# A change to a kernel

A Trainium2 kernel in Tile for eight cores. Each change is traced through the code before it is run; then its result is given, and at the end why.

## The kernel

This version passes the check below. Parts that the changes do not touch are left out, as marked.

~~~python
import concourse.bass as bass
import concourse.tile as tile
from concourse import mybir
from concourse.libnrt import PhysicalAddress, get_dma_mask_from_physical, logical_to_physical_core_id
BF = mybir.dt.bfloat16
F32 = mybir.dt.float32
U16 = mybir.dt.uint16
OP = mybir.AluOpType
AF = mybir.ActivationFunctionType
AX = mybir.AxisListType
ET = mybir.EngineType
PS = bass.MemoryType.PSUM
GROUPS = [list(range(8))]
I_DIM = 2752
NEL = I_DIM * 1024
EPS = 1e-5
KB = 1024
def input_shard_spec():
    eight = ("core_a", "core_b", "hbm")
    return {
        "x": (eight, None),
        "cond_128": (eight, None),
        "L0_ffn_w_gate": (eight, None),
        "L0_ffn_w_up": (eight, None),
    }
def kernel(tc: tile.TileContext, ins: dict, outs: list) -> None:
    nc = tc.nc
    out = outs[0]
    x, cond = ins["x"], ins["cond_128"]
    w_gate, w_up, w_down = ins["L0_ffn_w_gate"], ins["L0_ffn_w_up"], ins["L0_ffn_w_down"]
    with (
        tc.tile_pool(name="keep", bufs=1) as keep,
        tc.tile_pool(name="big", bufs=1) as big,
        tc.tile_pool(name="psgu", bufs=2, space=PS) as psgu,
        tc.tile_pool(name="pstr", bufs=3, space=PS) as pstr,
        tc.tile_pool(name="pssm", bufs=1, space=PS) as pssm,
        tc.tile_pool(name="dram", bufs=1, space=bass.MemoryType.DRAM) as dram,
        tc.manual_schedule(engines={ET.PE, ET.DVE, ET.Activation, ET.SP, ET.Pool}),
    ):
        inter = keep.tile([128, 22, 512], BF, name="inter")
        x_sb = keep.tile([128, 4, 1024], BF, name="x_sb")
        identb = keep.tile([128, 128], BF, name="identb")
        thr = keep.tile([128, 2], F32, name="thr")
        thrd = keep.tile([128, 2], F32, name="thrd")
        scal = keep.tile([128, 4], F32, name="scal")
        sumg_all = keep.tile([128, 8, 4], BF, name="sumg_all")
        meet_all = keep.tile([1, 8, 2], F32, name="meet_all")
        met = keep.tile([1, 16], F32, name="met")
        sumd_all = keep.tile([128, 8, 8], BF, name="sumd_all")
        OFF_D = 64 * KB + 22528
        OFF_K = 138 * KB + 512
        OFF_S = 167 * KB + 512
        stD = big.tile([128, 22, 128], BF, name="stD", offset=OFF_S)
        hT = big.tile([128, 8, 512], BF, name="hT", offset=OFF_K)
        stA = [big.tile([128, 2, 8, 128], BF, name=f"stA{t}", offset=OFF_K + (8 + 4 * t) * KB) for t in range(2)]
        gts = [big.tile([128, 2, 512], BF, name=f"gt{i}", offset=OFF_K + (16 + 2 * i) * KB) for i in range(3)]
        uqs = [big.tile([128, 2, 512], BF, name=f"uq{i}", offset=OFF_K + (22 + 2 * i) * KB) for i in range(2)]
        stR = big.tile([128, 2, 8, 88], BF, name="stR", offset=OFF_K + 26 * KB)
        Ag = [big.tile([128, 8, 1, 4, 128], BF, name=f"Ag{i}", offset=8 * KB * i) for i in range(2)]
        Au = big.tile([128, 8, 1, 8, 128], BF, name="Au", offset=16 * KB)
        A1 = big.tile([128, 8, 2, 8, 128], BF, name="A1", offset=32 * KB)
        R1 = big.tile([128, 8, 2, 8, 88], BF, name="R1", offset=64 * KB)
        off = OFF_D
        def early(shape, dt, name):
            nonlocal off
            t = big.tile(shape, dt, name=name, offset=off)
            n = 1
            for s in shape[1:]:
                n *= s
            n *= 4 if dt == F32 else 2
            off += (n + 31) // 32 * 32
            return t
        natD = early([128, I_DIM], BF, "natD")
        natDr = early([128, 704], BF, "natDr")
        abd = early([128, 688], BF, "abd")
# ... lines 76 to 80 left out
        natDt = big.tile([128, 22, 4, 32], BF, name="natDt", offset=off)
# ... lines 82 to 106 left out
        OFF_W = 108 * KB
        Tt = big.tile([128, 4, 4, 256], BF, name="Tt", offset=OFF_W)
        Sb = [big.tile([128, 4, 4, 128], BF, name=f"Sb{i}", offset=OFF_W + 8 * KB + 4 * KB * i) for i in range(3)]
        Fb = [
            [big.tile([128, 256], F32, name=f"F{i}{v}", offset=OFF_W + 20 * KB + 4 * KB * i + KB * v) for v in range(4)]
            for i in range(2)
        ]
        def allgather(cc, k, dst, src, pat):
            inc = cc.remote_dma_broadcast_einops(dst[:], src[:], remote_sem=cc.sems[k], repeat=pat)
            cc.wait_inc(cc.sems[k], inc, acquire=[dst[:]])
        def quant(ap, n, th):
            nc.vector.tensor_scalar(out=ta[:, 0:n], in0=ap, scalar1=-1.0, scalar2=th, op0=OP.mult, op1=OP.is_gt)
            nc.vector.tensor_scalar(out=tb[:, 0:n], in0=ap, scalar1=th, scalar2=None, op0=OP.is_gt)
            nc.vector.tensor_tensor(out=ap, in0=tb[:, 0:n], in1=ta[:, 0:n], op=OP.subtract)
        def transposes(blocks, pt=None, o=0):
            if pt is None:
                pt = pstr.tile([128, 1024], BF, name="tr")
            for ap, kk, wd in blocks:
                nc.tensor.transpose(pt[0:wd, o : o + kk], ap, identb[0:kk, 0:kk])
                o += kk
            return pt
        def own_transposes(nat, t, k0=0, k1=8, pt=None):
            return transposes([(nat[:, t, k * 128 : k * 128 + 128], 128, 128) for k in range(k0, k1)], pt, k0 * 128)
        def rest_transposes(j):
            rst = rstU if j else rstG
            return transposes([(rst[:, k * 128 : k * 128 + 128], 88, 128) for k in range(8)])
        nab = 0
        def absb(src, p, n, dst=None):
            nonlocal nab
            if dst is None:
                dst = ab[nab]
                nab += 1
            nc.vector.tensor_scalar(
                out=dst[0:p, 0:n].bitcast(U16), in0=src.bitcast(U16), scalar1=0x7FFF, scalar2=None, op0=OP.bitwise_and
            )
            return dst
        def colsum(out_ap, src, p, n, first, last):
            cs = [(o, min(128, n - o)) for o in range(0, n, 128)]
            cs.insert(1, cs.pop())
            for i, (o, w) in enumerate(cs):
                nc.tensor.matmul(
                    out_ap[0:w],
                    lhsT=src[0:p, o : o + w],
                    rhs=oneb[0:p, :],
                    start=first and i == 0,
                    stop=last and i == len(cs) - 1,
                )
        with (
            tc.collective(
                replica_groups=GROUPS, shared_outs=[sumg_all[:], Ag[0][:], Ag[1][:], Au[:], A1[:], R1[:], sumd_all[:]], sems=7
            ) as cc,
        ):
            def col(ap):
                return ap.rearrange("(p o) -> p o", o=1)
            nc.vector.memset(warm[:], 0.0)
            nc.vector.memset(ones1[:], 1.0)
            wn = lambda w: w[0:256, :].rearrange("(t p) h -> p t h", p=128)
            nc.sync.dma_start(out=natG[:, 0, :], in_=wn(w_gate)[:, 0, :])
            nc.scalar.dma_start(out=condn[:], in_=cond[:, :])
            nc.sync.dma_start(out=W0b[:], in_=ins["L0_cond_W0"][:, :])
            nc.scalar.dma_start(out=bcol[:, 0:1], in_=col(ins["L0_cond_b0"][:]))
            nc.scalar.dma_start(out=bcol[:, 1:2], in_=col(ins["L0_cond_b1"][:]))
            nc.scalar.activation(out=gel[:], in_=ones1[:], func=AF.Gelu)
            nc.sync.dma_start(out=W1b[:], in_=ins["L0_cond_W1"][:, :])
            nc.sync.dma_start(out=natG[:, 1, :], in_=wn(w_gate)[:, 1, :])
            nc.sync.dma_start(out=b2b[:], in_=ins["L0_cond_b2"][:].rearrange("(o k) -> o k", o=1))
            nc.sync.dma_start(out=rstG[:], in_=w_gate[256:344, :])
            for t in range(2):
                nc.sync.dma_start(out=natU[:, t, :], in_=wn(w_up)[:, t, :])
            nc.sync.dma_start(out=rstU[:], in_=w_up[256:344, :])
            wsrc = ins["L0_cond_weight"][:, :, :, :].rearrange("k o i u -> (k o) (i u)").rearrange("(c p) i -> p c i", p=128)
            nc.sync.dma_start(out=wk[:], in_=wsrc)
            nc.sync.dma_start(out=bk[:], in_=ins["L0_cond_bias_k"][:, :])
            xsrc = x[:, :, :].rearrange("b i h -> (b i) h").rearrange("(m p) h -> p m h", p=128)
            for q in range(2):
                nc.sync.dma_start(out=x_sb[:, :, q * 512 : q * 512 + 512], in_=xsrc[:, :, q * 512 : q * 512 + 512])
            nc.gpsimd.dma_start(out=W2b[:], in_=ins["L0_cond_W2"][:, :])
            nc.gpsimd.memset(identf[:], 0.0)
            nc.gpsimd.affine_select(
                out=identf[:], in_=identf[:], compare_op=OP.not_equal, fill=1.0, base=0, pattern=[[-1, 128]], channel_multiplier=1
            )
            pid_dve = nc.vector.partition_id()
            nc.vector.memset(oneb[:], 1.0)
            nc.vector.memset(oned[:], 1.0)
            nc.vector.memset(row0[:], 0.0)
            for e in range(2):
                nc.vector.memset(row0[64 * e : 64 * e + 1, :], 1.0)
            nc.vector.tensor_copy(out=identb[:], in_=identf[:])
            nc.vector.tensor_add(out=id2[:], in0=identf[:, 0:64], in1=identf[:, 64:128])
            nc.gpsimd.tensor_copy(out=id2e[:], in_=id2[:].unsqueeze(2).broadcast_to([128, 64, 8]))
            pid_pe = nc.tensor.partition_id()
            pwm = psgu.tile([128, 512], F32, name="pg")
            def busy(n, w=512):
                for _ in range(n):
                    nc.tensor.matmul(pwm[:, 0:w], lhsT=warm[:, 0:128], rhs=warm[:, 0:w], start=True, stop=True)
            W1 = early([128, 128], F32, "W1")
            W2 = early([128, 8], F32, "W2")
# ... lines 204 to 208 left out
            pc = pssm.tile([128, 8], BF, name="sm")
# ... lines 210 to 213 left out
            p0 = pssm.tile([128, 8], F32, name="sm")
# ... lines 215 to 220 left out
            p1 = pssm.tile([128, 8], F32, name="sm")
# ... lines 222 to 227 left out
            p2 = pssm.tile([8, 8], F32, name="sm")
# ... lines 229 to 241 left out
            pq = psgu.tile([128, 2], F32, name="pu")
# ... lines 243 to 251 left out
            pa = pssm.tile([128, 5, 8], F32, name="sm")
# ... lines 253 to 266 left out
            Rc = early([128, 4, 64, 8], BF, "Rc")
            def rc(eng, c, b1=8):
                eng.tensor_tensor(
                    out=Rc[:, c, :, 0:b1],
                    in0=id2e[:, :, 0:b1],
                    in1=attb[:, c, 0:b1].unsqueeze(1).broadcast_to([128, 64, b1]),
                    op=OP.mult,
                )
# ... lines 275 to 284 left out
            ptu1 = own_transposes(natU, 1)
            colsum(pq[:, 1:2], aU1, 128, 1024, False, False)
            colsum(pq[:, 1:2], aUr, 88, 1024, False, True)
            for dst in (acc[:], acc2[:, 0:2]):
                nc.scalar.activation(out=dst, in_=pq[:], func=AF.Copy, scale=0.5 / NEL, bias=0.5 * EPS / 1024)
            nc.gpsimd.tensor_tensor(out=acc2[:, 2:4], in0=acc[:], in1=acc2[:, 0:2], op=OP.subtract)
            allgather(cc, 0, sumg_all, acc2, "R p f -> S p R f")
            pbB = psgu.tile([128, 512], F32, name="pg")
            for b in range(8):
                nc.tensor.matmul(
                    pbB[:, b * 64 : b * 64 + 64],
                    lhsT=attT[:, b : b + 1].broadcast_to([8, 128]),
                    rhs=bk[:],
                    start=b == 0,
                    stop=b == 7,
                )
            agbB = early([128, 512], BF, "agbB")
            nc.scalar.copy(out=agbB[:], in_=pbB[:])
            nc.vector.tensor_copy(out=stR[:, 0, :, :], in_=ptr[0][:, 0:704].rearrange("p (a b) -> p a b", a=8))
            pid_pool = nc.gpsimd.partition_id()
            for n in range(2):
                row = nc.gpsimd.snap(pid_pool * 64 + n * 512)
                nc.gpsimd.dma_start(out=natD[64 * n : 64 * n + 64, :], in_=w_down[bass.ds(row, 64), :])
            pw = [psgu.tile([128, 4, 64], F32, name="pu"), pssm.tile([128, 4, 64], F32, name="sm")]
            order = (0, 2, 1, 3)
            for i, c in enumerate(order):
                for e in range(2):
                    nc.tensor.matmul(
                        pw[e][64 * e : 64 * e + 64, :, :],
                        lhsT=wk[:, c, :],
                        rhs=Rc[:, c, :, :].rearrange("p o (m e) -> p e m o", e=2)[:, e, :, :],
                        start=i == 0,
                        stop=i == 3,
                    )
            ptr.append(rest_transposes(1))
            nc.scalar.copy(out=aw[0:64, :, :], in_=pw[0][0:64, :, :])
            nc.scalar.copy(out=stA[0][:, 1, :, :], in_=ptu0[:].rearrange("p (a b) -> p a b", a=8))
            nc.vector.tensor_copy(out=aw[64:128, :, :], in_=pw[1][64:128, :, :])
            halves = [(t, j, k0) for t in range(2) for j in range(2) for k0 in (0, 4)]
            def cmp(i, buf, sign):
                if i < 8:
                    t, j, k0 = halves[i]
                    nc.vector.tensor_scalar(
                        out=buf[:, i % 2 * 512 : i % 2 * 512 + 512],
                        in0=stA[t][:, j, k0 : k0 + 4, :].rearrange("p a b -> p (a b)"),
                        scalar1=sign,
                        scalar2=thr[:, j : j + 1],
                        op0=OP.mult,
                        op1=OP.is_gt,
                    )
# ... lines 335 to 354 left out
            def hmat(q, on_act):
                if q == 3:
                    ph = [pool.tile([128, 2, 4, 64], F32, name=n) for pool, n in ((pstr, "tr"), (pssm, "sm"))]
                else:
                    ph = [psgu.tile([128, 2, 4, 64], F32, name=n) for n in ("pg", "pu")]
# ... lines 360 to 380 left out
                def evacuate(on, kks=(0, 1)):
                    for e in range(2):
# ... lines 383 to 386 left out
                        for kk in kks:
# ... lines 388 to 391 left out
                            else:
                                nc.vector.tensor_tensor(
                                    out=dst[:, kk, :, :], in0=ph[e][:, kk, :, :], in1=agv[:, :, e, :], op=OP.add
                                )
                return evacuate
            ACT, DVE, MIX = (True, True), (False, False), (False, True)
# ... lines 398 to 400 left out
            psb = pssm.tile([128, 32], F32, name="sm")
            nc.tensor.matmul(psb[:], lhsT=oneb[:].broadcast_to([128, 128]), rhs=sumg_all[:].rearrange("p r f -> p (r f)"), start=True, stop=True)
            nc.vector.tensor_reduce(out=thr[:], in_=psb[:].rearrange("p (x f) -> p f x", f=2), axis=AX.X, op=OP.add)
            ev(nc.vector, (1,))
            hmat(1, (ACT, ACT))(nc.scalar)
# ... lines 406 to 408 left out
            B21, B22 = (hT[:, 4:8, n * 256 : n * 256 + 256] for n in range(2))
            sub = lambda eng, o, x0, x1: eng.tensor_tensor(out=o, in0=x0, in1=x1, op=OP.subtract)
            ev = hmat(3, (ACT, MIX))
            own_quant(0)
            allgather(cc, 1, Ag[0], stA[0][:, 0:1, 0:4, :], "R p a b c -> S p R a b c")
            own_quant(1, lambda: ev(nc.vector))
            ev(nc.scalar)
            nc.scalar.copy(out=stA[1][:, 1, :, :], in_=ptu1[:].rearrange("p (a b) -> p a b", a=8))
            nc.scalar.copy(out=stR[:, 1, :, :], in_=ptr[1][:, 0:704].rearrange("p (a b) -> p a b", a=8))
            allgather(cc, 6, Ag[1], stA[0][:, 0:1, 4:8, :], "R p a b c -> S p R a b c")
            for k in (0, 2):
                sub(nc.gpsimd, T1[:, k : k + 2], B12[:, k : k + 2], B11[:, k : k + 2])
            own_quant(2)
            own_quant(3)
            allgather(cc, 2, Au, stA[0][:, 1:2, :, :], "R p a b c -> S p R a b c")
            for k in (0, 2):
                sub(nc.gpsimd, T3[:, k : k + 2], B22[:, k : k + 2], B12[:, k : k + 2])
            hTf = [hT[:, k, :] for k in range(8)]
            def gate(lg):
                pg = psgu.tile([128, 512], F32, name="pg")
                for k in range(8):
                    nc.tensor.matmul(pg[:], lhsT=lg(k), rhs=hTf[k], start=k == 0, stop=k == 7)
                gs = keep.tile([128, 512], BF, name="gs", bufs=2)
                nc.scalar.copy(out=gs[:], in_=pg[:])
                return gs
            def up(lu):
                pu = psgu.tile([128, 512], F32, name="pu")
                for k in range(8):
                    nc.tensor.matmul(pu[:], lhsT=lu(k), rhs=hTf[k], start=k == 0, stop=k == 7)
                return pu
            def glu(dst, pu, gs):
                nc.vector.tensor_tensor(out=dst, in0=pu[:], in1=gs[:], op=OP.mult)
            def own_glu(t, pu, gs):
                us = keep.tile([128, 512], BF, name="us")
                nc.scalar.copy(out=us[:], in_=pu[:])
                nc.gpsimd.tensor_tensor(out=own_dst(t), in0=us[:], in1=gs[:], op=OP.mult)
            def own_dst(t):
                sv = nc.gpsimd.snap(pid_pool % 8)
                return inter[:, bass.ds(sv * 2 + t, 1), :].rearrange("p a b -> p (a b)")
            gs0 = gate(lambda k: stA[0][:, 0, k, :])
            pu0 = up(lambda k: stA[0][:, 1, k, :])
            own_glu(0, pu0, gs0)
            nc.vector.memset(stD[64:128, 21, :], 0.0)
            nc.gpsimd.memset(inter[64:128, 21, :], 0.0)
            own_quant(4)
            own_quant(5)
            own_quant(6)
            own_quant(7)
            allgather(cc, 3, A1, stA[1], "R p a b c -> S p R a b c")
            sub(nc.vector, T2, B22, T1)
            gs1 = gate(lambda k: stA[1][:, 0, k, :])
            def rest_quant(j):
                quant(stR[:, j, :, :].rearrange("p a b -> p (a b)"), 704, thr[:, j : j + 1])
                if j:
                    allgather(cc, 4, R1, stR, "R p a b c -> S p R a b c")
            def down_blocks(i):
                if i < 4:
                    nc.vector.transpose(
                        out=natDt[:, 4 * i : 4 * i + 4, :, :].rearrange("p (r u) q o -> p r (u q o)", u=2),
                        in_=natD[:].rearrange("p (r i) -> p r i", r=8)[:, 2 * i : 2 * i + 2, 0:256],
                    )
                else:
                    nc.vector.transpose(
                        out=natDt[:, 16:22, :, :].rearrange("p c q o -> p (c q o)")[:, 0:704], in_=natDr[:]
                    )
            def down_move():
                for pb in range(4):
                    for q in range(4):
                        c = 22 if q < 2 else 21
                        nc.sync.dma_start(
                            out=stD[32 * q : 32 * q + 32, 0:c, 32 * pb : 32 * pb + 32],
                            in_=natDt[32 * pb : 32 * pb + 32, 0:c, q, :],
                        )
            def down_abs(i):
                cols = slice(i * 688, i * 688 + 688)
                nc.scalar.activation(out=abd[:], in_=natD[:, cols], func=AF.Abs, accum_out=accd[:, i : i + 1])
            def down_exchange():
                nc.gpsimd.tensor_copy(out=sumd_mine[:, 0:4], in_=accd[:])
                nc.gpsimd.tensor_tensor(out=sumd_mine[:, 4:8], in0=accd[:], in1=sumd_mine[:, 0:4], op=OP.subtract)
                allgather(cc, 5, sumd_all, sumd_mine, "R p f -> S p R f")
            def down_scale():
                psb2 = pssm.tile([128, 64], F32, name="sm")
# ... lines 491 to 496 left out
                )
                nc.vector.tensor_reduce(out=thrd[:, 1:2], in_=psb2[:], axis=AX.X, op=OP.add)
                nc.vector.tensor_scalar(
                    out=thrd[:, 0:1], in0=thrd[:, 1:2], scalar1=0.5 / NEL, scalar2=0.5 * EPS, op0=OP.mult, op1=OP.add
                )
            def down_quant(c0, c1):
                quant(stD[:, c0:c1, :].rearrange("p a b -> p (a b)"), (c1 - c0) * 128, thrd[:, 0:1])
            def scales():
                ts = nc.vector.tensor_scalar
                ts(out=scal[:, 0:2], in0=thr[:, 0:2], scalar1=2.0, scalar2=-EPS, op0=OP.mult, op1=OP.add)
                ts(out=scal[:, 2:3], in0=thrd[:, 0:1], scalar1=2.0, scalar2=-EPS, op0=OP.mult, op1=OP.add)
                nc.vector.tensor_tensor(out=scal[:, 3:4], in0=scal[:, 0:1], in1=scal[:, 1:2], op=OP.mult)
                nc.vector.tensor_tensor(out=scal[:, 3:4], in0=scal[:, 3:4], in1=scal[:, 2:3], op=OP.mult)
            R2 = big.tile([128, 8, 1408], BF, name="R2", offset=0)
            def relayout(eng, k, j):
                cp = eng.copy if eng is nc.scalar else eng.tensor_copy
                if j == 0:
                    cp(out=R2[:, k, 0:704].rearrange("p (r i) -> p r i", r=8), in_=R1[:, :, 0, k, :])
                else:
                    cp(out=R2[:, k, 768:1384].rearrange("p (r i) -> p r i", r=7), in_=R1[:, 0:7, 1, k, :])
            def relayout_last(i):
                if i == 0:
                    nc.gpsimd.tensor_copy(out=R2[:, :, 1384:1408], in_=R1[:, 7, 1, :, 0:24])
                else:
                    nc.gpsimd.tensor_copy(out=R2[:, :, 704:768], in_=R1[:, 7, 1, :, 24:88])
            ids = {}
            def ident(eng, pid, j):
                if (eng, j) not in ids:
                    ids[eng, j] = eng.snap((pid + j) % 8)
                return ids[eng, j]
            class Task:
                def __init__(self, up_, blocks=None, r2=None, gt=None, dst=None, after=None):
                    self.a, self.after = None, after
                    self.up, self.blocks, self.r2, self.gt, self.dst = up_, blocks, r2, gt, dst
                def lw(self, i, k):
                    if self.r2 is not None:
                        return R2[:, k, self.r2[i] : self.r2[i] + 128]
                    buf, j, q = self.blocks[i]
                    if j is None:
                        return buf(slice(k, k + 1)).rearrange("p a b -> p (a b)")
                    sp = ident(nc.tensor, pid_pe, j)
                    if isinstance(buf, list):
                        buf, k = buf[k // 4], k % 4
                    return buf[:, bass.ds(sp, 1), q, k, :].rearrange("p a b -> p (a b)")
                def A(self, eng, pid, i, h):
                    if self.r2 is not None:
                        return R2[:, 4 * h : 4 * h + 4, self.r2[i] : self.r2[i] + 128]
                    buf, j, q = self.blocks[i]
                    if j is None:
                        return buf(slice(4 * h, 4 * h + 4))
                    sv = ident(eng, pid, j)
                    if isinstance(buf, list):
                        buf, h = buf[h], 0
                    return buf[:, bass.ds(sv, 1), q, 4 * h : 4 * h + 4, :].rearrange("p a k b -> p (a k) b")
            tasks = []
            def add_pair(gb, ub, dst, at=None):
                gt = keep.tile([128, 2, 512], BF, name="gt", bufs=3) if False else None
                g = Task(False, *gb)
                u = Task(True, *ub, gt=g, dst=dst)
                return g, u
            def slot_dst(j, t):
                def f(eng, pid, c0, c1):
                    sv = ident(eng, pid, j)
                    return inter[:, bass.ds(sv * 2 + t, 1), c0:c1].rearrange("p a b -> p (a b)")
                return f
            def fix_dst(c):
                return lambda eng, pid, c0, c1: inter[:, c, c0:c1]
            r2_at = lambda i: (i * 128, i * 128 + 128)
            prs = []
# ... lines 566 to 582 left out
            def mixed_after(t):
                gm = keep.tile([128, 512], BF, name="us")
                nc.gpsimd.tensor_tensor(out=own_dst(1), in0=t.q[:, 0, :], in1=gs1[:], op=OP.mult)
                nc.scalar.copy(out=gm[0:64, :], in_=t.q[64:128, 1, :])
                nc.gpsimd.tensor_tensor(out=inter[0:64, 21, :], in0=t.q[0:64, 1, :], in1=gm[0:64, :], op=OP.mult)
# ... lines 588 to 592 left out
            def prep(n):
                if n >= len(tasks):
                    return
                t = tasks[n]
                S = t.S = Sb[n % 3]
                S1, S2, S3, S4 = (S[:, i, :, :] for i in range(4))
                v, g = (nc.vector, pid_dve), (nc.gpsimd, pid_pool)
                sub(nc.gpsimd, S3, t.A(*g, 0, 0), t.A(*g, 1, 0))
                nc.vector.tensor_tensor(out=S1, in0=t.A(*v, 1, 0), in1=t.A(*v, 1, 1), op=OP.add)
                sub(nc.vector, S2, S1, t.A(*v, 0, 0))
                sub(nc.vector, S4, t.A(*v, 0, 1), S2)
            rl = [(k, j) for k in range(8) for j in range(2)]
            sides = []
            def side():
                if sides:
                    relayout(nc.scalar, *sides.pop(0))
            def prod(ps, lw, rhs, start=False):
                for k in range(4):
                    nc.tensor.matmul(
                        ps[:], lhsT=lw(k), rhs=rhs[:, k, :], start=start and k == 0, stop=k == 3, skip_group_check=not start
                    )
            def gated(t, i):
                nc.gpsimd.tensor_tensor(
                    out=t.dst[i](nc.gpsimd, pid_pool, 0, 512), in0=t.q[:, i, :], in1=t.gt.q[:, i, :], op=OP.mult
                )
            def finish(t):
                prod(t.b, lambda k: t.lw(1, 4 + k), T4)
                p1 = t.F[0]
                add = lambda o, x0, x1: nc.vector.tensor_tensor(out=o, in0=x0, in1=x1, op=OP.add)
                add(t.q[:, 1, 0:256], t.b[:], p1[:])
                if t.up:
                    gated(t, 1)
                if t.after:
                    t.after(t)
            nq = [0, 0]
            def first(n):
                t = tasks[n]
                t.a = pstr.tile([128, 256], F32, name="tr") if n == 1 else psgu.tile([128, 256], F32, name="pg")
                t.F = Fb[n % 2]
                prod(t.a, lambda k: t.lw(0, k), B11, start=True)
                nc.scalar.copy(out=t.F[0][:], in_=t.a[:])
            def run(n):
                t = tasks[n]
                S = t.S
                sw = lambda i: lambda k: S[:, i, k, :]
                add = lambda o, x0, x1: nc.vector.tensor_tensor(out=o, in0=x0, in1=x1, op=OP.add)
                if t.a is None:
                    first(n)
                a = t.a
                c = psgu.tile([128, 256], F32, name="pu")
                t.q = (uqs[nq[1] % 2] if t.up else gts[nq[0] % 3])
                nq[t.up] += 1
                p1, p5, V, Q = t.F
                def P3():
                    prod(a, lambda k: t.lw(0, 4 + k), B21)
                    nc.scalar.copy(out=t.q[:, 0, 0:256], in_=a[:])
                def P5():
                    prod(c, sw(0), T1, start=True)
                    nc.scalar.copy(out=p5[:], in_=c[:])
                    side()
                if n == 0:
                    first(1)
                    P3()
                    P5()
                t.b = pstr.tile([128, 256], F32, name="tr")
                side()
                prod(t.b, sw(1), T2, start=True)
                add(V[:], t.b[:], p1[:])
                if n:
                    P5()
                nc.gpsimd.tensor_tensor(out=Q[:], in0=p1[:], in1=p5[:], op=OP.add)
                if n not in (0, 1, 4):
                    prep(n + 2)
                if n == 1:
                    prep(2)
                if n:
                    P3()
                    finish(tasks[n - 1])
                prod(c, sw(3), B22)
                add(t.q[:, 0, 256:512], c[:], V[:])
                if t.up:
                    gated(t, 0)
                side()
                side()
                prod(t.b, sw(2), T3)
                add(t.q[:, 1, 256:512], t.b[:], Q[:])
                if n == 0:
                    sub(nc.vector, T4, B21, T2)
                if n in (1, 4):
                    prep(n + 2)
            prep(0)
            prep(1)
            def step(n):
                run(n)
                if n == 1:
                    nc.gpsimd.tensor_copy(
                        out=natDr[:].rearrange("p (r i) -> p r i", r=8),
                        in_=natD[:].rearrange("p (r i) -> p r i", r=8)[:, :, 256:344],
                    )
                if n in (2, 3):
                    rest_quant(n - 2)
                if n < 4:
                    down_abs(n)
                for i, at_ in enumerate((1, 4, 5, 5, 6)):
                    if n == at_:
                        down_blocks(i)
# ... lines 699 to 704 left out
                    down_move()
                if 10 <= n < 13:
                    c = (0, 8, 15, 22)
                    down_quant(c[n - 10], c[n - 9])
                if n == 7:
                    sides.extend(rl)
                if n in (8, 10):
                    relayout_last(n // 10)
            for n in range(13):
                step(n)
        D = big.tile([128, 8, 22, 128], BF, name="D", offset=64 * KB)
        Sd = big.tile([128, 4, 11, 256], BF, name="Sd", offset=22 * KB)
        Td = [
            big.tile([128, 8, 11, 64], BF, name=f"Td{i}", offset=at * KB) for i, at in enumerate((44, 0, 116, 11))
        ]
        p3a, xv, xpa, p1a = (big.tile([128, 512], F32, name=f"dn{i}", offset=(108 + 2 * i) * KB) for i in range(4))
        p1s = [p1a, big.tile([128, 512], F32, name="p1b", offset=56 * KB)]
        p3s = [p3a, big.tile([128, 512], F32, name="p3b", offset=60 * KB)]
        xps = [xpa, big.tile([128, 512], F32, name="xpb", offset=114 * KB)]
        bs = [big.tile([128, 512], F32, name=f"bs{m}", offset=(110 - 2 * m) * KB) for m in range(2)]
        Tj = [big.tile([128, 4, 5, 64], BF, name=f"Tj{i}", offset=at) for i, at in enumerate((60 * KB, 11 * KB, 135 * KB + 512, 14 * KB))]
        Sj = [big.tile([128, 5, 128], BF, name=f"Sj{i}", offset=OFF_K + 24 * KB + 1280 * i) for i in range(4)]
        Yj = big.tile([128, 4, 64], BF, name="Yj", offset=62 * KB + 512)
        p1j, p5j, Vj, Qj = (
            big.tile([128, 256], F32, name=f"fj{i}", offset=at) for i, at in enumerate((112 * KB, 58 * KB, 59 * KB, 55 * KB))
        )
        o = big.tile([128, 4, 1024], BF, name="o", offset=127 * KB + 512)
        dst = out[:, :, :].rearrange("b i h -> (b i) h").rearrange("(r m p) h -> m p r h", r=8, p=128)
        half = [(0, 256), (256, 256)]
        parts = [[(0, 512)], half]
        pieces = [(0, 0, 0, 512), (1, 0, 0, 512), (0, 1, 0, 512), (2, 1, 0, 512), (2, 0, 0, 512)]
        for mm, n in ((1, 1), (3, 1), (3, 0)):
            pieces += [(mm, n, c0, w) for c0, w in half]
        at = {i: OFF_K + 8 * KB * (i - 2) for i in range(2, 5)}
        at.update({i: (64 + 4 * (i - 5)) * KB for i in range(5, 11)})
        allo = {}
        def landing(i0, i1, more=()):
            for i in range(i0, i1):
                w = pieces[i][3]
                if i in at:
                    allo[i] = big.tile([128, 8, w], BF, name=f"allo{i}", offset=at[i])
                else:
                    allo[i] = dram.tile([128, 8, w], BF, name=f"allo{i}")
            return tc.collective(
                replica_groups=GROUPS, shared_outs=[allo[i][:] for i in range(i0, i1)] + [t[:] for t in more], sems=i1 - i0 + len(more)
            )
        with (
            tc.collective(replica_groups=GROUPS, shared_outs=[D[:]], sems=1) as cc,
        ):
            allgather(cc, 0, D, stD, "R p a b -> S p R a b")
            def down_S(c0, c1):
                S1, S2, S3, S4 = (Sd[:, i, c0:c1, :] for i in range(4))
                A11, A21 = (inter[:, c0:c1, i * 256 : i * 256 + 256] for i in range(2))
                A12, A22 = (inter[:, 11 + c0 : 11 + c1, i * 256 : i * 256 + 256] for i in range(2))
                nc.vector.tensor_tensor(out=S1, in0=A21, in1=A22, op=OP.add)
                sub(nc.vector, S2, S1, A11)
                sub(nc.vector, S3, A11, A21)
                sub(nc.vector, S4, A12, S2)
            J11, J12 = (D[:, 4 * n : 4 * n + 4, 11:16, 0:64] for n in range(2))
            J21, J22 = (D[:, 4 * n : 4 * n + 4, 16:21, 0:64] for n in range(2))
            Tj1, Tj2, Tj3, Tj4 = (t[:] for t in Tj)
            for n in range(13, 20):
                run(n)
                if 15 <= n < 19:
                    down_S(*((0, 1), (1, 2), (2, 4), (4, 6))[n - 15])
            sub(nc.gpsimd, Tj1, J12, J11)
            p1_first = psgu.tile([128, 512], F32, name="pg")
            def P1_chunks(c0, c1):
                for c in range(c0, c1):
                    nc.tensor.matmul(
                        p1_first[:], lhsT=inter[:, c, 0:128], rhs=D[:, :, c, 0:64], start=c == 0, stop=c == 10
                    )
            P1_chunks(0, 4)
            finish(tasks[-1])
            P1_chunks(4, 11)
            sub(nc.gpsimd, Tj3, J22, J12)
            X11, X21 = (inter[:, 11:16, t : t + 128] for t in (0, 128))
            X12, X22 = (inter[:, 16:21, t : t + 128] for t in (0, 128))
            Sj1, Sj2, Sj3, Sj4 = (t[:] for t in Sj)
            sub(nc.gpsimd, Yj[:], D[:, 0:4, 21, 0:64], D[:, 4:8, 21, 0:64])
            B11, B12 = (D[:, :, 0:11, 64 * n : 64 * n + 64] for n in range(2))
            B21, B22 = (D[:, :, 11:22, 64 * n : 64 * n + 64] for n in range(2))
            T1, T2, T3, T4 = (t[:] for t in Td)
            e11, e12 = (stD[:, 0:11, 64 * n : 64 * n + 64] for n in range(2))
            e21, e22 = (stD[:, 11:22, 64 * n : 64 * n + 64] for n in range(2))
            sub(nc.vector, e11, e12, e11)
            sub(nc.vector, e12, e22, e12)
            sub(nc.vector, e22, e22, e11)
            sub(nc.vector, e21, e21, e22)
            own_T = (e11, e22, e12, e21)
            q = tasks[-1].q
            nc.vector.tensor_tensor(out=inter[:, 20, :], in0=q[:, 1, :], in1=q[:, 0, :], op=OP.mult)
            nc.vector.tensor_tensor(out=Sj1, in0=X21, in1=X22, op=OP.add)
            sub(nc.vector, Sj2, Sj1, X11)
            sub(nc.vector, Sj3, X11, X21)
            sub(nc.vector, Sj4, X12, Sj2)
            sub(nc.vector, Tj2, J22, Tj1)
            sub(nc.vector, Tj4, J21, Tj2)
        with landing(0, 5, (meet_all, *Td)) as cc:
            inc_T = {}
            for i in (1, 0, 2, 3):
                inc_T[i] = cc.remote_dma_broadcast_einops(
                    Td[i][:], own_T[i], remote_sem=cc.sems[6 + i], repeat="R p a b -> S p R a b"
                )
            def arrived(i):
                cc.wait_inc(cc.sems[6 + i], inc_T[i], acquire=[Td[i][:]])
            cc_of = [(cc, i) for i in range(5)]
            def dprod(ps, lw, rhs, c0, w, start=False):
                s0 = c0 // 64
                for c in range(11):
                    nc.tensor.matmul(
                        ps[:],
                        lhsT=lw(c),
                        rhs=rhs[:, s0 : s0 + w // 64, c, :],
                        start=start and c == 0,
                        stop=c == 10,
                        skip_group_check=not start,
                    )
            def scaled_add(x, y, out_):
                nc.vector.scalar_tensor_tensor(
                    out=out_, in0=x, scalar=scal[:, 3:4], in1=y, op0=OP.mult, op1=OP.add
                )
            sent = 0
            def send(*parts_):
                m, n, c0, w = pieces[sent]
                o0 = n * 512 + c0
                for ps, base in parts_:
                    scaled_add(ps, base, o[:, m, o0 : o0 + w // len(parts_)])
                    o0 += w // len(parts_)
                sent_from_o()
            def sent_from_o():
                nonlocal sent
                m, n, c0, w = pieces[sent]
                cols = slice(n * 512 + c0, n * 512 + c0 + w)
                nc.scalar.dma_start(out=dst[m, :, 0, cols], in_=o[:, m, cols])
                cc_, i = cc_of[sent]
                send_to_rank0(tc, cc_, cc_.sems[i], allo[sent], o[:, m, cols], dst[m, :, 1:8, cols])
                sent += 1
            xs = lambda mm, n, c0, w: x_sb[:, mm, n * 512 + c0 : n * 512 + c0 + w]
            def A(m, i, h):
                t0 = i * 256 + m * 128
                return lambda c: inter[:, 11 * h + c, t0 : t0 + 128]
            def S(m, i):
                return lambda c: Sd[:, i, c, m * 128 : m * 128 + 128]
            banks = {}
            def P1(m):
                a = psgu.tile([128, 512], F32, name=("pg", "pu")[m]) if m else p1_first
                if m:
                    dprod(a, A(m, 0, 0), B11, 0, 512, start=True)
                nc.scalar.copy(out=p1s[m][:], in_=a[:])
            def jprod(ps, X, Y, start=False):
                for c in range(5):
                    nc.tensor.matmul(
                        ps[:], lhsT=X[:, c, :], rhs=Y[:, :, c, :], start=start and c == 0, stop=c == 4, skip_group_check=not start
                    )
            def jlast(ps, m, Y):
                t0 = m * 128
                nc.tensor.matmul(ps[:], lhsT=inter[:, 21, t0 : t0 + 128], rhs=Y, start=False, stop=True, skip_group_check=True)
            def P2():
                L0, L1 = (D[:, 4 * n : 4 * n + 4, 21, 0:64] for n in range(2))
                lo, hi = slice(0, 256), slice(256, 512)
                a = psgu.tile([128, 256], F32, name="pg")
                c = psgu.tile([128, 256], F32, name="pu")
                b = pstr.tile([128, 256], F32, name="tr")
                jprod(a, X11, J11, start=True)
                nc.scalar.copy(out=p1j[:], in_=a[:])
                jprod(b, Sj2, Tj2, start=True)
                nc.vector.tensor_tensor(out=Vj[:], in0=b[:], in1=p1j[:], op=OP.add)
                scaled_add(Vj[:], bs[0][:, hi], bs[0][:, hi])
                jprod(c, Sj1, Tj1, start=True)
                nc.scalar.copy(out=p5j[:], in_=c[:])
                scaled_add(p1j[:], bs[1][:, lo], bs[1][:, lo])
                down_S(6, 8)
                jprod(a, X12, J21)
                jlast(a, 0, L0)
                jprod(c, Sj4, J22)
                jlast(c, 0, L1)
                send((a[:], bs[0][:, lo]), (c[:], bs[0][:, hi]))
                nc.vector.tensor_tensor(out=Qj[:], in0=p1j[:], in1=p5j[:], op=OP.add)
                scaled_add(Qj[:], bs[1][:, hi], bs[1][:, hi])
                jprod(b, Sj3, Tj3)
                jlast(b, 1, L1)
                down_S(8, 11)
                scaled_add(b[:], bs[1][:, hi], o[:, 1, hi])
                return b
            def P2_end(b):
                lo, hi = slice(0, 256), slice(256, 512)
                jprod(b, X22, Tj4)
                jlast(b, 1, Yj[:])
                scaled_add(b[:], bs[1][:, lo], o[:, 1, lo])
                sent_from_o()
            def P3(m, ps=None):
                for c0, w in ps or parts[m]:
                    banks["c", m, c0] = psgu.tile([128, w], F32, name=("pu", "pg")[m])
                    dprod(banks["c", m, c0], S(m, 3), B22, c0, w, start=True)
            def minus_P3(m):
                p1, p3, xp = p1s[m], p3s[m], xps[m]
                scaled_add(p1[:], xs(m + 2, 0, 0, 512), xp[:])
                for c0, w in parts[m]:
                    f = slice(c0, c0 + w)
                    nc.vector.tensor_tensor(out=p3[:, f], in0=p1[:, f], in1=banks["c", m, c0][:], op=OP.subtract)
                for c0, w in parts[m]:
                    f = slice(c0, c0 + w)
                    scaled_add(p3[:, f], xs(m + 2, 1, c0, w), p3[:, f])
            def P6(m):
                for c0, w in parts[m]:
                    f = slice(c0, c0 + w)
                    banks["b", m, c0] = b = pstr.tile([128, w], F32, name="tr")
                    dprod(b, S(m, 1), T2, c0, w, start=True)
                    nc.vector.tensor_tensor(out=xv[:, f], in0=b[:], in1=p1s[m][:, f], op=OP.add)
                    scaled_add(xv[:, f], xs(m, 1, c0, w), xv[:, f])
            def P5(m):
                for c0, w in parts[m]:
                    f = slice(c0, c0 + w)
                    dprod(banks["c", m, c0], S(m, 0), T1, c0, w)
                    send((banks["c", m, c0][:], xv[:, f]))
                    scaled_add(banks["c", m, c0][:], p3s[m][:, f], p3s[m][:, f])
            def P7(m):
                for c0, w in parts[m]:
                    dprod(banks["b", m, c0], S(m, 2), T3, c0, w)
                    send((banks["b", m, c0][:], p3s[m][:, c0 : c0 + w]))
            def P4(m):
                for c0, w in parts[m]:
                    dprod(banks["b", m, c0], A(m, 1, 1), T4, c0, w)
                    send((banks["b", m, c0][:], xps[m][:, c0 : c0 + w]))
            P1(0)
            P1(1)
            for m in range(2):
                scaled_add(p1s[m][:], xs(m, 0, 0, 512), bs[m][:])
            b = P2()
            P3(0)
            P2_end(b)
            inc = cc.remote_dma_broadcast_einops(
                meet_all[:], thr[0:1, :], remote_sem=cc.sems[5], repeat="R p f -> S p R f"
            )
            cc.wait_inc(cc.sems[5], inc, acquire=[meet_all[:]])
            nc.gpsimd.tensor_copy(out=met[:], in_=meet_all[:].rearrange("p r f -> p (r f)"))
            minus_P3(0)
            P3(1, half[:1])
            arrived(1)
            P6(0)
            arrived(0)
            P5(0)
            arrived(2)
            P7(0)
            P3(1, half[1:])
            minus_P3(1)
            arrived(3)
            P4(0)
            P6(1)
        with landing(5, 11) as cc:
            cc_of += [(cc, i) for i in range(6)]
            P5(1)
            P7(1)
            P4(1)
def send_to_rank0(tc, cc, sem, allo, src, dst):
    for arm in tc.SwitchCoreId([ET.Pool, ET.SP], n=256):
        node = arm.node_id_4 & 1
# ... lines 963 to 966 left out
        if r == 0:
            cc.wait_entry_barrier(synchronizes=[allo[:]])
            cc.wait_inc(sem, sum(bin(k).count("1") for k in masks[1:]), acquire=[allo[:]])
            tc.nc.sync.dma_start(out=dst, in_=allo[:, 1:8, :])
        else:
            pa = PhysicalAddress.from_phys(phys[0])
            cc.remote_dma(
                allo[:, r, :], src, remote_sem=sem, pid=pa.pnc, routing_id=pa.rid, dma_engine_mask=masks[r]
            )
~~~

## The check

Each version is built for the chip and then run in the instruction-level simulator with its race detector on. The run must end, and the outputs must be finite and agree with the reference within bounds. A version can fail by a data race, a semaphore race, a deadlock, NaN or inf, wrong values, a read of memory that it has not written, or a refusal by the build. The simulator fills memory that was never written with NaN and refuses most reads of bytes that still belong to an earlier tile. Tile gives a tile its slot at its first write; tiles of one tag take their slots in the order in which the code first writes them, while other ready work may be reordered; a deadlock over slots is found when the kernel is built. The race detector takes semaphore waits and drains, with what follows from them, as order. Queue order serves between TensorE's matmuls and transposes, except in the row-tile case below; on another engine it does not order a compute instruction's write after an earlier compute instruction's read, whatever the distance. It also counts as data races, when nothing orders them, two engines on one PSUM bank and 32-partition quadrant, reads included; two matmuls from different row tiles of one tiling mode into one bank and quadrant; and two Pool instructions in which different Q7 cores both read or both write the same 16 partitions, the cores being counted from each operand's start partition. A wait on an engine's compute instruction covers its earlier compute instructions. Most reads of SBUF or PSUM bytes last written under another tensor's name are refused, padding included.

## Change 1, to the kernel above

~~~diff
--- before.py
+++ after.py
@@ -180,6 +180,8 @@
             xsrc = x[:, :, :].rearrange("b i h -> (b i) h").rearrange("(m p) h -> p m h", p=128)
             for q in range(2):
                 nc.sync.dma_start(out=x_sb[:, :, q * 512 : q * 512 + 512], in_=xsrc[:, :, q * 512 : q * 512 + 512])
+            pid_sp = nc.sync.partition_id()
+            rows_sp = [nc.sync.snap(pid_sp * 64 + n * 512) for n in range(2)]
             nc.gpsimd.dma_start(out=W2b[:], in_=ins["L0_cond_W2"][:, :])
             nc.gpsimd.memset(identf[:], 0.0)
             nc.gpsimd.affine_select(
@@ -302,9 +304,9 @@
             nc.scalar.copy(out=agbB[:], in_=pbB[:])
             nc.vector.tensor_copy(out=stR[:, 0, :, :], in_=ptr[0][:, 0:704].rearrange("p (a b) -> p a b", a=8))
             pid_pool = nc.gpsimd.partition_id()
+            nc.gpsimd.memset(natD[:, 0:1], 0.0)
             for n in range(2):
-                row = nc.gpsimd.snap(pid_pool * 64 + n * 512)
-                nc.gpsimd.dma_start(out=natD[64 * n : 64 * n + 64, :], in_=w_down[bass.ds(row, 64), :])
+                nc.sync.dma_start(out=natD[64 * n : 64 * n + 64, :], in_=w_down[bass.ds(rows_sp[n], 64), :])
             pw = [psgu.tile([128, 4, 64], F32, name="pu"), pssm.tile([128, 4, 64], F32, name="sm")]
             order = (0, 2, 1, 3)
             for i, c in enumerate(order):
@@ -722,7 +724,7 @@
         p3s = [p3a, big.tile([128, 512], F32, name="p3b", offset=60 * KB)]
         xps = [xpa, big.tile([128, 512], F32, name="xpb", offset=114 * KB)]
         bs = [big.tile([128, 512], F32, name=f"bs{m}", offset=(110 - 2 * m) * KB) for m in range(2)]
-        Tj = [big.tile([128, 4, 5, 64], BF, name=f"Tj{i}", offset=at) for i, at in enumerate((60 * KB, 11 * KB, 135 * KB + 512, 14 * KB))]
+        Tj = [big.tile([128, 4, 5, 64], BF, name=f"Tj{i}", offset=at) for i, at in enumerate((60 * KB, OFF_K, 135 * KB + 512, OFF_K + 3 * KB))]
         Sj = [big.tile([128, 5, 128], BF, name=f"Sj{i}", offset=OFF_K + 24 * KB + 1280 * i) for i in range(4)]
         Yj = big.tile([128, 4, 64], BF, name="Yj", offset=62 * KB + 512)
         p1j, p5j, Vj, Qj = (
@@ -735,7 +737,7 @@
         pieces = [(0, 0, 0, 512), (1, 0, 0, 512), (0, 1, 0, 512), (2, 1, 0, 512), (2, 0, 0, 512)]
         for mm, n in ((1, 1), (3, 1), (3, 0)):
             pieces += [(mm, n, c0, w) for c0, w in half]
-        at = {i: OFF_K + 8 * KB * (i - 2) for i in range(2, 5)}
+        at = {i: OFF_K + 8 * KB * (i - 2) for i in range(3, 5)}
         at.update({i: (64 + 4 * (i - 5)) * KB for i in range(5, 11)})
         allo = {}
         def landing(i0, i1, more=()):
@@ -752,22 +754,30 @@
             tc.collective(replica_groups=GROUPS, shared_outs=[D[:]], sems=1) as cc,
         ):
             allgather(cc, 0, D, stD, "R p a b -> S p R a b")
-            def down_S(c0, c1):
+            def down_S(c0, c1, eng=nc.vector):
                 S1, S2, S3, S4 = (Sd[:, i, c0:c1, :] for i in range(4))
                 A11, A21 = (inter[:, c0:c1, i * 256 : i * 256 + 256] for i in range(2))
                 A12, A22 = (inter[:, 11 + c0 : 11 + c1, i * 256 : i * 256 + 256] for i in range(2))
-                nc.vector.tensor_tensor(out=S1, in0=A21, in1=A22, op=OP.add)
-                sub(nc.vector, S2, S1, A11)
-                sub(nc.vector, S3, A11, A21)
-                sub(nc.vector, S4, A12, S2)
+                eng.tensor_tensor(out=S1, in0=A21, in1=A22, op=OP.add)
+                sub(eng, S2, S1, A11)
+                sub(eng, S4, A12, S2)
+                sub(eng, S3, A11, A21)
             J11, J12 = (D[:, 4 * n : 4 * n + 4, 11:16, 0:64] for n in range(2))
             J21, J22 = (D[:, 4 * n : 4 * n + 4, 16:21, 0:64] for n in range(2))
             Tj1, Tj2, Tj3, Tj4 = (t[:] for t in Tj)
+            e11, e12 = (stD[:, 0:11, 64 * n : 64 * n + 64] for n in range(2))
+            e21, e22 = (stD[:, 11:22, 64 * n : 64 * n + 64] for n in range(2))
             for n in range(13, 20):
                 run(n)
-                if 15 <= n < 19:
-                    down_S(*((0, 1), (1, 2), (2, 4), (4, 6))[n - 15])
-            sub(nc.gpsimd, Tj1, J12, J11)
+                if 15 <= n < 18:
+                    down_S(*((0, 1), (1, 2), (2, 4))[n - 15])
+                if n == 17:
+                    sub(nc.vector, e11, e12, e11)
+                    sub(nc.vector, e12, e22, e12)
+                if n == 18:
+                    sub(nc.vector, e22, e22, e11)
+                    sub(nc.vector, e21, e21, e22)
+            sub(nc.vector, Tj1, J12, J11)
             p1_first = psgu.tile([128, 512], F32, name="pg")
             def P1_chunks(c0, c1):
                 for c in range(c0, c1):
@@ -777,20 +787,15 @@
             P1_chunks(0, 4)
             finish(tasks[-1])
             P1_chunks(4, 11)
-            sub(nc.gpsimd, Tj3, J22, J12)
+            sub(nc.vector, Tj3, J22, J12)
+            down_S(4, 8, nc.gpsimd)
             X11, X21 = (inter[:, 11:16, t : t + 128] for t in (0, 128))
             X12, X22 = (inter[:, 16:21, t : t + 128] for t in (0, 128))
             Sj1, Sj2, Sj3, Sj4 = (t[:] for t in Sj)
-            sub(nc.gpsimd, Yj[:], D[:, 0:4, 21, 0:64], D[:, 4:8, 21, 0:64])
+            sub(nc.vector, Yj[:], D[:, 0:4, 21, 0:64], D[:, 4:8, 21, 0:64])
             B11, B12 = (D[:, :, 0:11, 64 * n : 64 * n + 64] for n in range(2))
             B21, B22 = (D[:, :, 11:22, 64 * n : 64 * n + 64] for n in range(2))
             T1, T2, T3, T4 = (t[:] for t in Td)
-            e11, e12 = (stD[:, 0:11, 64 * n : 64 * n + 64] for n in range(2))
-            e21, e22 = (stD[:, 11:22, 64 * n : 64 * n + 64] for n in range(2))
-            sub(nc.vector, e11, e12, e11)
-            sub(nc.vector, e12, e22, e12)
-            sub(nc.vector, e22, e22, e11)
-            sub(nc.vector, e21, e21, e22)
             own_T = (e11, e22, e12, e21)
             q = tasks[-1].q
             nc.vector.tensor_tensor(out=inter[:, 20, :], in0=q[:, 1, :], in1=q[:, 0, :], op=OP.mult)
@@ -801,11 +806,15 @@
             sub(nc.vector, Tj2, J22, Tj1)
             sub(nc.vector, Tj4, J21, Tj2)
         with landing(0, 5, (meet_all, *Td)) as cc:
+            inc = cc.remote_dma_broadcast_einops(
+                meet_all[:], thr[0:1, :], remote_sem=cc.sems[5], repeat="R p f -> S p R f"
+            )
             inc_T = {}
             for i in (1, 0, 2, 3):
                 inc_T[i] = cc.remote_dma_broadcast_einops(
                     Td[i][:], own_T[i], remote_sem=cc.sems[6 + i], repeat="R p a b -> S p R a b"
                 )
+            down_S(8, 11, nc.gpsimd)
             def arrived(i):
                 cc.wait_inc(cc.sems[6 + i], inc_T[i], acquire=[Td[i][:]])
             cc_of = [(cc, i) for i in range(5)]
@@ -874,7 +883,6 @@
                 jprod(c, Sj1, Tj1, start=True)
                 nc.scalar.copy(out=p5j[:], in_=c[:])
                 scaled_add(p1j[:], bs[1][:, lo], bs[1][:, lo])
-                down_S(6, 8)
                 jprod(a, X12, J21)
                 jlast(a, 0, L0)
                 jprod(c, Sj4, J22)
@@ -884,7 +892,6 @@
                 scaled_add(Qj[:], bs[1][:, hi], bs[1][:, hi])
                 jprod(b, Sj3, Tj3)
                 jlast(b, 1, L1)
-                down_S(8, 11)
                 scaled_add(b[:], bs[1][:, hi], o[:, 1, hi])
                 return b
             def P2_end(b):
@@ -934,9 +941,6 @@
             b = P2()
             P3(0)
             P2_end(b)
-            inc = cc.remote_dma_broadcast_einops(
-                meet_all[:], thr[0:1, :], remote_sem=cc.sems[5], repeat="R p f -> S p R f"
-            )
             cc.wait_inc(cc.sems[5], inc, acquire=[meet_all[:]])
             nc.gpsimd.tensor_copy(out=met[:], in_=meet_all[:].rearrange("p r f -> p (r f)"))
             minus_P3(0)
~~~

### Trace

1. The diff, hunk by hunk.
 - SP takes `partition_id()` and two `snap`s (`rows_sp`).
 - Pool gains `memset(natD[:, 0:1])`; both `w_down` loads move from Pool to SP.
 - `Tj[1]` and `Tj[3]` move from 11 KB and 14 KB to `OFF_K` and `OFF_K + 3 KB`.
 - `at` starts at 3, so `allo[2]` becomes a DRAM tile.
 - `down_S` takes an engine and swaps S3 with S4. The four e-subtractions on `stD` move to n == 17 and 18; `Tj1`, `Tj3`, `Yj` go from Pool to DVE. Chunks 4..8 and 8..11 of `down_S` go to Pool; the DVE calls at n == 18 and in `P2` go.
 - The `meet_all` broadcast moves to the start of `landing(0, 5)`; its wait stays.

2. The `natD` load. `rows_sp[n] = pid*64 + n*512`. Core 0 reads rows 0..63 and 512..575; core 3 reads 192..255 and 704..767; core 7 reads 448..511 and 960..1023. The upper bound is 1024, inside `w_down` as before, and the registers are now SP's, which issues the DMA. Neither dtype changes (BF tile; the old load was a plain row slice too), but does the source dtype matter, since a cast needs the Pool queue? `x`, `w_gate` and others are already loaded into BF tiles on `nc.sync`, and `x_sb` likewise, while `W2b` and `w_down` used Pool. The inputs' dtype lines are not printed, but `natG` takes `w_gate`, a sister weight, from SP into a tile on which `absb` does a U16 bitcast. The same kind of weight is therefore loaded uncast. Nothing printed makes `w_down` differ.

3. The new Pool memset writes column 0 on 128 partitions; the two loads then write partitions 0..63 and 64..127, all 2752 columns. Could the zero land after the data? Both write the tile `natD`, in code order memset then DMA, and Tile makes the SP DMA wait for the Pool write. Column 0 ends as data. Could that wait close a cycle? The memset stands behind `allgather(cc, 0, ...)`, whose sources come from earlier PE, DVE, ACT and Pool work and from SP loads issued before it. None of those needs an SP instruction after the `natD` load, so the wait ends. The readers (`down_abs`, `down_blocks`, the `natDr` copy) come later under the same name.

4. `Tj` addresses. One tile is 4*5*64*2 = 2560 B. `Tj2` takes OFF_K+0..2560 and `Tj4` OFF_K+3072..5632. `hT` covers OFF_K..OFF_K+8 KB. Is `hT` still read when they are written? Its last PE readers are the products of run(19); `finish(tasks[-1])` uses R2 weights and the tile `T4`. `sub(nc.vector, Tj2, ...)` stands after all of them, and Tile holds the write until the overlapped tile's readers are done. No hT access follows, since `B11` and the rest are rebound to `D` slices. The slot opens.

5. Landing areas. `allo[3]` is at OFF_K+8..16 KB, `allo[4]` at +16..24 KB; neither meets 0..5632 B. `Sj` starts at +24 KB. `allo[2]` goes through `dram.tile`, [128, 8, 512], as pieces 0 and 1 already do; rank 0's `dma_start(out=dst, in_=allo[:, 1:8, :])` accepts such a tile. `send_to_rank0` is partly left out; its printed lines do not depend on the memory of `allo`.
 Td3 spans 11..22 KB and formerly overlapped the old `Tj2` and `Tj4`; now it overlaps only dead R2 bytes (0..22 KB). Td0 is 44..55 KB, Td1 0..11, Td2 116..127. So no shared output sits on a tile that `P2` still reads.

6. Does an early broadcast overtake something? The peers may write Td after the entry barrier, whose condition is that these slots are free. R2's last read is `finish(tasks[-1])`, before the block; the Sb tiles (116..128 KB) are last read in run(19). The Pool instruction newly placed behind the broadcasts, `down_S(8, 11)`, touches Sd (22..44 KB) and `inter`, none of it a shared output. A Pool stalled at the barrier therefore withholds nothing the barrier needs, on this core or a peer.

7. The e-subtractions. At n == 17: e11 = e12 - e11, e12 = e22 - e12; at n == 18: e22 = e22 - e11, e21 = e21 - e22. Same four in the same order. Is `stD` still being sent as `D` at that point? `allgather(cc, 0, D, stD, ...)` reads `stD`, and a wait for D's arrival here says nothing of this core's data arriving elsewhere. The old e-writes needed that very read to be over as well; the order comes from Tile, which records the DMA as a reader of `stD` and makes the DVE write wait for it. That wait can now be longer, so could it hang? The send needs D's slot (64..108 KB) free everywhere: R1 (64..86 KB) is last read by the relayouts. Sixteen entries are queued after step 7, four `side()` calls per run from n = 8 empty them at n = 11, and `relayout_last` is called at 8 and 10. All precede run(13), so the send does not depend on DVE after n == 17.

8. Would quantisation still touch `stD`? `down_quant` runs at n = 10..12 only. The names `e11`..`e22` are defined before the loop, and `own_T` is built afterwards.

9. `down_S` coverage: (0,1), (1,2), (2,4), (4,8), (8,11): all 11 chunks once. Chunks 4..8 read inter 4..7 and 15..18, after `finish(tasks[-1])`; the only chunk still to be written then is 20 (`inter[:, 20, :]`). Chunks 8..11 read 8..10 and 19..21, and stand after that DVE write, in the next block. S4 = A12 - S2 and S3 = A11 - A21 are independent, so the swap changes no value. `P3(0)` reads S4 after the last call. The operands are bf16 in SBUF, legal on Pool; every one starts at partition 0, so each Q7 core stays in its own 16 partitions. The Trainium skill's GPSIMD page says Pool instructions are no barrier between cores, but S1 to S2 stays inside one core's partitions, and Tile adds the waits besides.

10. `Tj1`, `Tj3`, `Yj` on DVE. They read D, acquired by the D wait. `Tj1` stands ahead of `finish`'s DVE add: DVE stops there until D arrives, which needs peers' sends, issued before run(13). PE's `P1_chunks(0, 4)` waits for D likewise. All inputs are SBUF tensors from partition 0, so the two-quadrant hang clause is not met.

11. The meet. `thr` is written long before and not rewritten. Semaphore 5 receives only this broadcast: indices 0..4 are pieces, 6..9 Td, ten in all against 5 + 5. `inc` survives to the wait, because `allgather`'s own is local and Td uses `inc_T`. The wait now proves only that peers entered the block, not that they finished `P2`. Does a later access lean on that? The sends have their own entry barrier; Td uses waits on 6..9; `met` has no printed reader. The second landing at 64..88 KB overlaps D but carries its own `shared_outs`, so the release of D's bytes to it does not rest on `meet_all`.

12. Weighing. The riskiest new access is the early DVE overwrite of `stD` while D is being sent; the line `allgather(cc, 0, D, stD, ...)` makes the send a recorded reader, and the write waits for it. Next is the weaker meet: no printed line relies on its coming after `P2`. Nothing followed here reaches a failure, so a pass is forecast.

Verdict before the run: it passes the check (chance of passing: 77 in 100).

### Result

The version passed the check.

## Why change 1 passed

A near version deadlocked:

~~~text
concourse.bass_interp.DeadlockException: Deadlock detected!
Tile Td3_1266 (needed by I-1649, InstRemoteDMABroadcastHostgenTriggerAnt from kernel.py::808) is waiting for a slot of tag 'offset=11264 bytes=11264 bufs=1 align_bytes=32' of pool 'big' (bufs=1); live tiles on the bytes of that tag's free slots: Tj3_1279.
If tiles on the same bytes must be live at the same time, give one of them other bytes, for example with offset= or a larger ring window.
Core 0, ins I-1650, InstRegisterAlu from kernel.py::808 deadlocked waiting for instruction I-1649, InstRemoteDMABroadcastHostgenTriggerAnt from kernel.py::808 to start in instruction I-1650
[cut]
~~~

From that version to this one:

~~~diff
--- before.py
+++ after.py
@@ -725,5 +725,5 @@
         xps = [xpa, big.tile([128, 512], F32, name="xpb", offset=114 * KB)]
         bs = [big.tile([128, 512], F32, name=f"bs{m}", offset=(110 - 2 * m) * KB) for m in range(2)]
-        Tj = [big.tile([128, 4, 5, 64], BF, name=f"Tj{i}", offset=at) for i, at in enumerate((60 * KB, 11 * KB, 135 * KB + 512, 14 * KB))]
+        Tj = [big.tile([128, 4, 5, 64], BF, name=f"Tj{i}", offset=at) for i, at in enumerate((60 * KB, OFF_K, 135 * KB + 512, OFF_K + 3 * KB))]
         Sj = [big.tile([128, 5, 128], BF, name=f"Sj{i}", offset=OFF_K + 24 * KB + 1280 * i) for i in range(4)]
         Yj = big.tile([128, 4, 64], BF, name="Yj", offset=62 * KB + 512)
@@ -738,5 +738,5 @@
         for mm, n in ((1, 1), (3, 1), (3, 0)):
             pieces += [(mm, n, c0, w) for c0, w in half]
-        at = {i: OFF_K + 8 * KB * (i - 2) for i in range(2, 5)}
+        at = {i: OFF_K + 8 * KB * (i - 2) for i in range(3, 5)}
         at.update({i: (64 + 4 * (i - 5)) * KB for i in range(5, 11)})
         allo = {}
~~~

The place most easily broken is the new Pool order: `down_S(8, 11, nc.gpsimd)` stands behind the opening of `landing(0, 5, (meet_all, *Td))` and the four `Td` broadcasts. `Td[3]` takes 11264 bytes at 11 KB, so 11..22 KB.

In the near version `Tj3` lay at 14 KB, inside those bytes. Its only reader is `jprod(b, X22, Tj4)` in `P2_end`. On PE that stands behind `P3(0)`, whose `dprod` reads `Sd` for `c in range(11)`, and chunks 8..10 come from the Pool call behind that opening. The opening's broadcast (`kernel.py::808`) waits for `Tj3`, `Tj3` for `P3(0)`, `P3(0)` for Pool. The message prints the first link: `Td3_1266`, needed by I-1649, waits on live `Tj3_1279`. The remaining links are likely, read from the code. `Tj1` at 11 KB is not named; its readers, the DVE line `sub(nc.vector, Tj4, J21, Tj2)` and the PE product `jprod(b, Sj2, Tj2, start=True)`, need no late chunk.

The rule, from the message, is that tiles on the same bytes that must be live together need other bytes. The line `OFF_K, 135 * KB + 512, OFF_K + 3 * KB` gives them, over dead `hT`; `range(3, 5)` takes `allo[2]` off those bytes.

The kernel before the change had the same overlap. There `down_S(8, 11)` ran on DVE inside `P2`, so a waiting broadcast held back nothing that `P3(0)` needed.

On a chip. No chip run of this version is shown, and a pass in the simulator leaves that open.

The trace in hindsight. Step 5 decided it: "no shared output sits on a tile that `P2` still reads". Steps 6 and 9 hold the other links, the Pool call behind the broadcasts and `P3(0)` reading S4, but the trace never joined them into the cycle that the move of `Tj` prevents; step 12 ranked the `stD` overwrite first instead.

Step 2's dtype argument rested on inference, since no input dtype is printed; steps 6 and 9 rested partly on the left-out task list, for the last `R2` reader and for chunk 20 being the last one written.

The pass settles for the checker the SP load of `w_down`, the early `stD` writes, the `inter` reads on Pool and the earlier meet.

To carry over. When work is moved onto a queue behind a broadcast whose destination shares bytes with a live tile, follow that tile's last reader back through its engine's earlier instructions and check that none needs the moved work.
